# A change to a kernel

A Trainium2 kernel in raw Bass. Each change is traced through the code before it is run; then its result is given, and at the end why.

## The inputs

From the reference program:

~~~python
kernel_name = 'mk_macaron_d1_jaxref_r8_ac6f80'
~~~

The reference program's inputs, by name, type and shape:

~~~text
L0_attn_qkv: float32 [4, 1024, 128]
L0_attn_Wq: float32 [128, 128]
L0_attn_bq: float32 [128]
L0_attn_Wk: float32 [128, 32]
L0_attn_bk: float32 [32]
L0_attn_Wv: float32 [128, 32]
L0_attn_bv: float32 [32]
L0_attn_Wo: float32 [128, 128]
L0_attn_bo: float32 [128]
L0_attn_slopes: float32 [16]
L0_ffn_gate_w: float32 [8, 128]
L0_ffn_lb_bias: float32 [8]
L0_ffn_expert_gate_w: float32 [8, 64, 128]
L0_ffn_expert_up_w: float32 [8, 64, 128]
L0_ffn_expert_down_w: float32 [8, 128, 64]
L0_ffn_shared_gate_w: float32 [128, 128]
L0_ffn_shared_up_w: float32 [128, 128]
L0_ffn_shared_down_w: float32 [128, 128]
~~~

## The kernel

This version passes the check below. Parts that the changes do not touch are left out, as marked.

~~~python
from collections import namedtuple
from contextlib import ExitStack
import concourse.bass as bass
from concourse import mybir
F32 = mybir.dt.float32
BF16 = mybir.dt.bfloat16
ALU = mybir.AluOpType
ACT = mybir.ActivationFunctionType
AX = mybir.AxisListType
P = 128
BATCH, SEQ, DM = 4, 1024, 128
TILES = BATCH * SEQ // P
GT = 4
GN = GT * P
GROUPS = TILES // GT
HEADS, KVH, DH = 16, 4, 8
HPG = HEADS // KVH
# ... lines 18 to 23 stand in the diff
BIAS_ROWS = 15
PROD = 16
QPART = [0, 0, 0, 1, 1, 2]
KPART = [0, 1, 2, 0, 1, 0]
K1 = 96
WROW = 96
K2 = WROW + 2 * HPG
LOADS = 1 + len(QPART) + len(KPART)
HALF = 512
QT = HALF // P
STEPS = [(j, kt) for j in range(2) for kt in range(QT * (j + 1))]
NSTEP = len(STEPS)
NEXP = NSTEP * HPG
def pass1_pieces():
    out = []
    for t in range(SEQ // P):
        w = P * (t % QT + 1)
        per = {1: 4, 2: 2, 3: 1, 4: 1}[t % QT + 1]
# ... lines 42 to 46 left out
PIECES = pass1_pieces()
NP1 = len(PIECES)
FIRST_HALF = sum(t < QT for t, *_ in PIECES)
# ... lines 50 to 55 stand in the diff
W0_STEP = 9
FFN_SEMS = ("ve", "rs", "xn", "T", "xT", "gl", "lg", "sig", "sel", "mT", "mk", "G", "U", "sg", "h", "tot", "tops",
            "wds", "Y", "yT", "T2", "x", "ch_up", "ch_down", "ve2", "rs2", "xn2", "Tb", "xTb", "Q", "K", "V", "qf",
            "kf", "pt", "v", "dw0", "dw1", "out")
FfnSems = namedtuple("FfnSems", FFN_SEMS)
def after(eng, sem, value):
    if not isinstance(value, int) or value > 0:
        eng.wait_ge(sem, value)
class Chain:
    def __init__(self, eng, sem):
        self.eng, self.sem = eng, sem
        self.base, self.n = 0, 0
    def at(self, base):
        self.base, self.n = base, 0
    def link(self, ins):
# ... lines 71 to 76 stand in the diff
    body(2, 0, False, False)
    with eng.Fori(1, (GROUPS - 2) // 2) as r:
# ... lines 79 to 87 left out
def macaron(nc, dram, out):
    ctx = ExitStack()
    with ctx:
        def sb(name, shape, dt=F32):
            return ctx.enter_context(nc.sbuf_tensor(name, shape, dt))
        def sem(name):
            return ctx.enter_context(nc.semaphore(name))
# ... lines 95 to 101 stand in the diff
        ident = c128[:, 0:P]
        onehot = c128[:, 3 * P:3 * P + HPG]
        rank = c128[:, 3 * P + HPG:3 * P + HPG + EXPERTS]
        cb = sb("cb", [P, 3 * P], BF16)
        ident_b, mask_qk, mask_kq = cb[:, 0:P], cb[:, P:2 * P], cb[:, 2 * P:3 * P]
        krows = sb("krows", [BIAS_ROWS + 1, SEQ])
        qpos = sb("qpos", [HEADS, SEQ])
        esel_f = sb("esel_f", [EXPERTS, MT * P])
        esel = sb("esel", [EXPERTS, MT * P], BF16)
        ones = sb("ones", [P, P])
        mhalf = sb("mhalf", [P, GT])
        wg = sb("wg", [P, HT, P])
        wu = sb("wu", [P, HT, P])
        wd = sb("wd", [P, HT, P])
        wds = sb("wds", [P, HT, P])
        gate_w = sb("gate_w", [P, EXPERTS])
        lb = sb("lb", [P, EXPERTS])
        wq = sb("wq", [P, P])
        wkv = sb("wkv", [P, 2 * KVH * DH])
        wo = sb("wo", [P, P])
        bq = sb("bq", [P, 1])
        bqs = sb("bqs", [P, 1])
        bk = sb("bk", [KVH * DH, 1])
# ... lines 125 to 130 stand in the diff
        mv = sb("mv", [P, GT, 2])
        ve = sb("ve", [P, GT])
        rstd = sb("rstd", [P, GT])
        idle = sb("idle", [P, 2])
        xn = sb("xn", [P, GT, P])
        xnT = sb("xnT", [P, 2, GN])
        sg = sb("sg", [P, 2, GN])
        lg = sb("lg", [P, GT, EXPERTS])
        sc = sb("sc", [P, GT, EXPERTS])
        top = sb("top", [P, 8, GT])
        pick = sb("pick", [P, 6, GT, EXPERTS])
        routed = sb("routed", [P, TILES, 2, EXPERTS])
        unsel = sb("unsel", [P, GT, EXPERTS], BF16)
        maskT = sb("maskT", [EXPERTS, 2, GN], BF16)
# ... lines 145 to 147 left out
        yT = sb("yT", [P, 2, GN])
# ... lines 149 to 153 left out
        v_all = sb("v_all", [P, UNITS, SEQ // P, DH])
        qs = sb("qs", [P, 2, HPG, SEQ], BF16)
        ks = sb("ks", [P, 2, SEQ], BF16)
        vb = sb("vb", [P, 2, SEQ // P, 32])
# ... lines 158 to 196 stand in the diff
        block = ctx.enter_context(nc.Block())
        def xt(c):
            return x[:, bass.ds(c * GT, GT), :]
        def bank(b):
            return ps[:, b, :]
# ... lines 202 to 220 stand in the diff
                n = slice(half * GN, half * GN + GN)
                dw = f1.dw1 if half else f1.dw0
                sp.dma_start(q_scr[b, :, :, n], qp[:, par]).then_inc(dw, 16)
# ... lines 224 to 230 stand in the diff
                                 q_units[i, :, a, :].rearrange("(h d) n -> d h n", d=DH)).then_inc(s, 16)
                    sp.dma_start(ks[r:r + DH, par, :], k_units[i, :, b, :]).then_inc(s, 16)
            store_parts(0, 0, 0)
# ... lines 234 to 242 stand in the diff
                store_parts(2 * b, b, 0)
                store_parts(2 * b + 1, b, 1)
            sp.wait_ge(f1.dw0, 32 * BATCH)
            sp.wait_ge(f1.dw1, 32 * BATCH)
            sp.wait_ge(a_pv, NSTEP)
            load_stack(2, 0, 2)
            sp.wait_ge(a_pv, 2 * NSTEP)
            load_stack(3, 1, 3)
            with sp.Fori(1, BATCH) as b:
                for g in range(KVH):
                    sp.wait_ge(a_pv, NSTEP * (KVH * b + g - 1))
                    load_stack(KVH * b + g, g % 2, g)
            od = out.rearrange("(c t p) f -> c p t f", t=GT, p=P)
            with sp.Fori(0, GROUPS) as c:
                sp.wait_ge(f2.x, c + 1)
                sp.dma_start(od[c], xt(c)).then_inc(f2.out, 16)
            sp.wait_ge(f2.out, 16 * GROUPS)
        @block.gpsimd
# ... lines 261 to 272 stand in the diff
                    after(pool, xn_sem, c)
# ... lines 274 to 292 stand in the diff
                    after(act, f.U, HT * (c - 1))
                    act.activation(xnT[:, par, :], bank(0), copy).then_inc(f.xT, 1)
# ... lines 295 to 298 left out
                def mask_T(c, par):
                    act.wait_ge(f.mT, c + 1)
                    after(act, f.G, HT * (c - 1))
                    act.activation(maskT[:, par, :], ps[0:EXPERTS, 2, 0:GN // 2].bitcast(BF16), copy)\
                       .then_inc(f.mk, 1)
                def silu(c, i, n2):
                    act.wait_ge(f.G, HT * c + i + 1)
# ... lines 306 to 322 stand in the diff
                    act.wait_ge(f.Y, c + 1)
                    after(act, f.T2, c - 1)
                    act.activation(yT[:, par, :], bank(par), copy).then_inc(f.yT, 1)
                def qk(c):
# ... lines 327 to 331 left out
                    act.activation(kf[:, :], ps[0:KVH * DH, 6, :], ACT.Identity, bias=bk[:, 0:1]).then_inc(f.kf, 1)
                def body(c, par, first, last):
# ... lines 334 to 337 left out
                    if qkv:
                        act.wait_ge(f.Tb, c + 1)
                        after(act, f.V, c - 1)
                        act.activation(xnT[:, par, :], bank(4), copy).then_inc(f.xTb, 1)
                y_T(0, 0)
                over_groups(act, body)
# ... lines 344 to 359 stand in the diff
                    for s, (j, kt) in enumerate(STEPS):
                        lo = max(0, kt - QT * j) * P
                        after(act, a_pv, NSTEP * i + s - 2)
# ... lines 363 to 375 stand in the diff
                over_units(act, body)
                out_evac(UNITS - 1, 1)
            def out_proj():
                def body(c, par, first, last):
                    act.wait_ge(o_T, c + 1)
                    after(act, o_y, c - 1)
# ... lines 382 to 387 stand in the diff
            ffn_up(f2)
            ffn_down(f2, False)
# ... lines 390 to 425 stand in the diff
                    ins = dve.bn_stats(stats[:, t, :], x[:, c * GT + t, :])
                ch.link(ins)
                dve.memset(idle[:, 1:2], 0.0)
# ... lines 429 to 431 left out
                dve.tensor_scalar(ve[:, :], mv[:, :, 1], EPS, None, V.add).then_inc(s_ve, 1)
# ... lines 433 to 438 left out
            def ffn_up(f, load_sem):
                ch = Chain(dve, f.ch_up)
                LN_LINKS, TOP_LINKS = 2, 17
                def norm(c):
                    ch.at((LN_LINKS + TOP_LINKS) * c)
                    if load_sem is not None:
                        dve.wait_ge(load_sem, 16 * c + 16)
                    layer_norm(c, ch, f.ve, f.rs, f.T, f.xn)
                def logits(c):
# ... lines 448 to 476 stand in the diff
                    dve.tensor_tensor(w1, m1, den, V.mult)
                    ch.link(dve.tensor_tensor(w2, m2, den, V.mult))
# ... lines 479 to 505 stand in the diff
                ch.link(dve.scalar_tensor_tensor(out=wmean[:, 0, :], in0=t2[:, 0, :], scalar=0.5,
                                                 in1=wmean[:, 2, :], op0=V.mult, op1=V.mult))
# ... lines 508 to 513 left out
                dve.tensor_scalar(wds[:, MT, :], wd[:, MT, :], 0.5, None, V.mult).then_inc(f.wds, 1)
            def ffn_down(f, qkv):
                ch = Chain(dve, f.ch_down)
                LN_LINKS, SPLIT_LINKS = 2, 6
                LINKS = LN_LINKS + SPLIT_LINKS
                def split(src, rest, parts, done, ready, c):
# ... lines 520 to 523 left out
                    dve.tensor_tensor(parts[:, 2, :], rest, parts[:, 1, :], V.subtract).then_inc(done, 1)
# ... lines 525 to 529 left out
                def values(c, b, half):
                    vin = ps[:, 7, 0:GT * KVH * DH].rearrange("p (t g d) -> p g t d", t=GT, g=KVH)
                    vout = v_all[:, bass.ds(KVH * b, KVH), GT * half:GT * half + GT, :]
                    for t in range(GT):
                        ins = dve.tensor_tensor(vout[:, :, t, :], vin[:, :, t, :],
                                                bv[:, :].rearrange("p (g d) -> p g d", g=KVH), V.add)
                    ins.then_inc(f.v, 1)
                def body(c, par, first, last, b=None):
                    dve.wait_ge(f.T2, c + 1)
                    ins = dve.tensor_tensor(xt(c), xt(c),
# ... lines 540 to 566 left out
                values(GROUPS - 1, BATCH - 1, 1)
            def attention():
                ch = Chain(dve, a_ch)
# ... lines 570 to 626 stand in the diff
                ch = Chain(dve, o_ch)
                def gather(c, b, half, par):
                    after(dve, o_T, c - 1)
                    src = attn[:, bass.ds(KVH * b, KVH), GT * half:GT * half + GT, :]
                    dst = sg[:, par, :].rearrange("p (t g e) -> p g t e", t=GT, g=KVH)
# ... lines 632 to 634 left out
                def residual(c, par):
# ... lines 636 to 638 left out
                    dve.tensor_tensor(xt(c), xt(c), bo[:, None, :].broadcast_to([P, GT, P]), V.add).then_inc(o_x, 1)
                dve.wait_ge(a_on, 2 * UNITS)
# ... lines 641 to 646 left out
                    gather(2 * b + 3, b + 1, 1, 1)
# ... lines 648 to 654 stand in the diff
            out_proj()
# ... lines 656 to 658 left out
        def _(pe):
            def mm(o, l, r, start=True, stop=True):
                return pe.matmul(o, l, r, start=start, stop=stop, skip_group_check=True)
            def turn(src, b):
                for t in range(GT):
                    ins = pe.transpose(ps[:, b, t * P:(t + 1) * P], src(t), ident)
                return ins
            def ffn_up(f):
                def xn_T(c):
                    pe.wait_ge(f.xn, c + 1)
                    after(pe, f.xT, c)
                    turn(lambda t: xn[:, t, :], 0).then_inc(f.T, 1)
# ... lines 671 to 677 left out
                def mask_T(c):
                    pe.wait_ge(f.sel, c + 1)
                    after(pe, f.mk, c)
                    o = ps[0:EXPERTS, 2, 0:GN // 2].bitcast(BF16)
# ... lines 682 to 709 stand in the diff
                    .then_inc(f.tops, 1)
            def ffn_down(f, qkv):
# ... lines 712 to 716 left out
                def project(c, par):
                    pe.wait_ge(f.xTb, c + 1)
                    after(pe, f.qf, c)
                    mm(bank(5), wq[:, :], xnT[:, par, :]).then_inc(f.Q, 1)
                    after(pe, f.kf, c)
                    mm(ps[0:KVH * DH, 6, :], wkv[:, 0:KVH * DH], xnT[:, par, :]).then_inc(f.K, 1)
# ... lines 723 to 727 left out
                def body(c, par, first, last):
                    pe.wait_ge(f.yT, c + 1)
                    after(pe, f.x, c - 1)
                    turn(lambda t: yT[:, par, t * P:(t + 1) * P], 2 + par).then_inc(f.T2, 1)
# ... lines 732 to 735 left out
                    if qkv:
                        pe.wait_ge(f.xn2, c + 1)
                        after(pe, f.xTb, c)
                        turn(lambda t: xn[:, t, :], 4).then_inc(f.Tb, 1)
                pe.wait_ge(f.wds, 1)
                down(0, 0)
# ... lines 742 to 783 stand in the diff
                lo = max(0, kt - QT * j) * P
# ... lines 785 to 816 stand in the diff
                        if s == OT1_STEP and not first:
                            out_T(i - 1, 1)
                        if s == OT0_STEP:
# ... lines 820 to 827 stand in the diff
                def body(c, par, first, last):
                    pe.wait_ge(o_an, c + 1)
                    after(pe, o_aT, c - 1)
                    turn(lambda t: sg[:, par, t * P:(t + 1) * P], par).then_inc(o_T, 1)
                    pe.wait_ge(o_aT, c + 1)
                    after(pe, o_x, c - 1)
                    for t in range(GT):
# ... lines 835 to 844 stand in the diff
            ffn_up(f2)
            ffn_down(f2, False)
def kernel(L0_attn_qkv, L0_attn_Wq, L0_attn_bq, L0_attn_Wk, L0_attn_bk, L0_attn_Wv, L0_attn_bv, L0_attn_Wo,
# ... lines 848 to 854 left out
    at = np.arange(P)
    c128 = np.zeros((P, 3 * P + HPG + EXPERTS), np.float32)
# ... lines 857 to 863 left out
    krows = np.zeros((BIAS_ROWS + 1, SEQ), np.float32)
    for part in range(3):
# ... lines 866 to 868 left out
    esel = np.zeros((EXPERTS, MT, P), np.float32)
    for e in range(EXPERTS):
        esel[e, e // 2, (e % 2) * INTER:(e % 2) * INTER + INTER] = 2.0 ** 30
    def up(experts, shared):
        w = np.concatenate([arr(experts).reshape(EXPERTS * INTER, DM), arr(shared)], 0)
        return arr(w.T.reshape(DM, HT, P))
# ... lines 875 to 893 left out
    dram = {n: nc.dram_tensor(f"in_{n}", a.shape, F32, kind="ExternalInput").ap() for n, a in data.items()}
# ... lines 895 to 898 left out
~~~

## The check

Each version is built for the chip and then run in the instruction-level simulator with its race detector on. The run must end, and the outputs must be finite and agree with the reference within bounds. A version can fail by a data race, a semaphore race, a deadlock, NaN or inf, wrong values, a read of memory that it has not written, or a refusal by the build. The simulator fills memory that was never written with NaN and refuses most reads of bytes that still belong to an earlier tile.

## Change 1, to the kernel above

~~~diff
--- before.py
+++ after.py
@@ -18,6 +18,7 @@
 UNITS = BATCH * KVH
 EXPERTS, INTER = 8, 64
 HT = (EXPERTS * INTER + 2 * INTER) // P
+TILE_ORDER = [HT - 1, *range(HT - 1)]
 MT = EXPERTS * INTER // P
 EPS = 1e-5
 QSCALE = float(DH) ** -0.5
@@ -50,6 +51,9 @@
 PER_STEP = [0, 1, 2, 3, 4, 4, 4, 4, 4, 4, 4, 4]
 assert sum(PER_STEP) == NP1 and len(PER_STEP) == NSTEP and NP1 % 2 == 0 and NEXP % 3 == 0
 STEP_START = [sum(PER_STEP[:s]) for s in range(NSTEP)]
+RING, SBANK, OBANK = 3, 3, 7
+START_ITEMS = NP1 + 1
+UNIT_ITEMS = NP1 + 4
 W1_STEP = 1
 OT1_STEP = 2
 OT0_STEP = 7
@@ -71,6 +75,18 @@
         self.n += 1
         ins.then_inc(self.sem, 1)
         self.eng.wait_ge(self.sem, self.base + self.n)
+class Ring:
+    def __init__(self):
+        self.base, self.bank0, self.n = 0, 0, 0
+    def unit(self, i, first):
+        before = START_ITEMS if first else START_ITEMS - 1 + UNIT_ITEMS * i
+        self.base, self.n = before, 0
+        self.bank0 = (START_ITEMS if first else START_ITEMS - 1) % RING
+    def take(self):
+        at = self.bank0 + self.n, self.base + self.n
+        self.n += 1
+        return at[0] % RING, at[1]
+assert UNIT_ITEMS % RING == 0
 def over_groups(eng, body):
     body(0, 0, True, False)
     body(1, 1, False, False)
@@ -95,7 +111,7 @@
         ps = ctx.enter_context(nc.psum_tensor("ps", [P, 8, 512], F32))
         q_scr = nc.dram_tensor("q_scr", [BATCH, HEADS * DH, 3, SEQ], BF16, kind="Internal").ap()
         k_scr = nc.dram_tensor("k_scr", [BATCH, KVH * DH, 3, SEQ], BF16, kind="Internal").ap()
-        bias_scr = nc.dram_tensor("bias_scr", [KVH, BIAS_ROWS, HPG, SEQ], BF16, kind="Internal").ap()
+        bias_scr = nc.dram_tensor("bias_scr", [HEADS, BIAS_ROWS + 1, SEQ], BF16, kind="Internal").ap()
         q_units = q_scr.rearrange("b (g m) r n -> (b g) m r n", g=KVH)
         k_units = k_scr.rearrange("b (g m) r n -> (b g) m r n", g=KVH)
         c128 = sb("c128", [P, 3 * P + HPG + EXPERTS])
@@ -125,6 +141,7 @@
         bv = sb("bv", [P, KVH * DH])
         bo = sb("bo", [P, P])
         slope = sb("slope", [HEADS, 8])
+        sparts = sb("sparts", [HEADS, 3], BF16)
         x = sb("x", [P, TILES, P])
         h_all = sb("h_all", [P, GROUPS, HT, GN])
         stats = sb("stats", [P, GT, 6])
@@ -158,39 +175,48 @@
         mx = sb("mx", [P, 2, 2, QT, HPG])
         mm_ = sb("mm_", [P, QT, HPG])
         wb = sb("wb", [P, QT, 2 * HPG], BF16)
+        wt = sb("wt", [P, HALF], BF16)
         osb = sb("osb", [P, 2, HALF])
         rden = sb("rden", [P, QT, HPG])
         attn = sb("attn", [P, UNITS, SEQ // P, HPG * DH])
         pr = h_all[:, 0:3, 0:HPG, :]
-        bias_st = qs[0:HEADS, :, :, :].rearrange("p a h n -> p (a h) n")
-        w_loads = [(c128, "c128"), (krows, "krows"), (qpos, "qpos"), (esel_f, "esel"), (gate_w, "gate_w"),
-                   (lb, "lb"), (bq, "bq"), (bk, "bk"), (bv, "bv"), (bo, "bo"), (wg, "wg"), (wu, "wu"), (wd, "wd"),
-                   (wq, "wq"), (wkv, "wkv"), (wo, "wo")]
+        qs_rows = qs[0:HEADS, :, :, :].rearrange("p a h n -> p (a h) n")
+        at_rows = attn[0:HEADS, 0:UNITS // 2].rearrange("p u t e -> p (u t e)").bitcast(BF16)\
+            .rearrange("p (r n) -> p r n", n=SEQ)
+        bias_st = [qs_rows[:, 0:4, :], qs_rows[:, 4:8, :], at_rows]
+        bias_f = h_all[0:HEADS, GROUPS - 1, 0:2, :].rearrange("p a n -> p (a n)")
+        bias_r = h_all[0:HEADS, GROUPS - 1, 2:4, :].rearrange("p a n -> p (a n)")
+        small_loads = [(c128, "c128"), (gate_w, "gate_w"), (lb, "lb"), (esel_f, "esel"), (slope[:, 0:1], "slopes"),
+                       (qpos, "qpos")]
+        ffn_loads = [(wg, "wg"), (wu, "wu")]
+        late_loads = [(wd, "wd"), (krows, "krows"), (bq, "bq"), (bk, "bk"), (bv, "bv"), (bo, "bo"), (wq, "wq"),
+                      (wkv, "wkv"), (wo, "wo")]
+        s_small = sem("s_small")
         s_w = sem("s_w")
-        s_slope = sem("s_slope")
+        s_late = sem("s_late")
         s_x0 = sem("s_x0")
         s_init = sem("s_init")
         s_cb = sem("s_cb")
         s_bst = sem("s_bst")
         s_bdma = sem("s_bdma")
         s_dve = sem("s_dve")
-        s_kones = sem("s_kones")
+        s_zero = sem("s_zero")
+        s_kz = sem("s_kz")
         s_ks0 = sem("s_ks0")
         def ffn_sems(n):
             return FfnSems(*[sem(f"f{n}_{name}") for name in FFN_SEMS])
         f1, f2 = ffn_sems(1), ffn_sems(2)
         a_ld = [sem("a_ld0"), sem("a_ld1")]
         a_vb = sem("a_vb")
-        a_p1 = sem("a_p1")
-        a_rd = sem("a_rd")
+        a_in = sem("a_in")
+        a_out = sem("a_out")
         a_w = sem("a_w")
-        a_wT = sem("a_wT")
+        a_wc = sem("a_wc")
         a_wr = sem("a_wr")
         a_sc = sem("a_sc")
         a_ex = sem("a_ex")
         a_pv = sem("a_pv")
         a_ov = sem("a_ov")
-        a_oT = sem("a_oT")
         a_on = sem("a_on")
         a_ch = sem("a_ch")
         o_an, o_T, o_aT, o_y, o_x, o_ch = (sem(f"o_{n}") for n in ("an", "T", "aT", "y", "x", "ch"))
@@ -202,19 +228,24 @@
         @block.sync
         def _(sp):
             xd = dram["x"].rearrange("(c t p) f -> c p t f", t=GT, p=P)
+            def load(names, s):
+                for dst, name in names:
+                    sp.dma_start(dst[tuple(slice(None) for _ in dst.shape)], dram[name]).then_inc(s, 16)
             sp.dma_start(x[:, 0:GT, :], xd[0]).then_inc(s_x0, 16)
-            sp.dma_start(slope[:, 0:1], dram["slopes"]).then_inc(s_slope, 16)
-            for dst, name in w_loads:
-                sp.dma_start(dst[tuple(slice(None) for _ in dst.shape)], dram[name]).then_inc(s_w, 16)
+            load(small_loads, s_small)
+            load(ffn_loads, s_w)
             with sp.Fori(1, GROUPS) as c:
                 sp.wait_ge(s_x0, 16 * c)
                 sp.dma_start(xt(c), xd[c]).then_inc(s_x0, 16)
+            load(late_loads, s_late)
             for part in range(3):
                 sp.wait_ge(s_bst, part + 1)
-                for g in range(KVH):
-                    sp.dma_start(bias_scr[g, 5 * part:5 * part + 5].rearrange("r h n -> h r n"),
-                                 bias_st[HPG * g:HPG * g + HPG, 0:5, :]).then_inc(s_bdma, 16)
-                sp.wait_ge(s_bdma, 16 * KVH * (part + 1))
+                st = bias_st[part]
+                for row in (0, 1):
+                    sp.dma_start(bias_scr[:, 5 * part + row, :], st[:, 0, :]).then_inc(s_bdma, 16)
+                sp.dma_start(bias_scr[:, 5 * part + 2:5 * part + 5, :], st[:, 1:4, :]).then_inc(s_bdma, 16)
+            sp.dma_start(bias_scr[:, BIAS_ROWS, :], bias_st[2][:, 3, :]).then_inc(s_bdma, 16)
+            sp.wait_ge(s_bdma, 16 * 10)
             def store_parts(c, b, half):
                 sp.wait_ge(f1.pt, 2 * c + 2)
                 par = half
@@ -224,7 +255,8 @@
                 sp.dma_start(k_scr[b, :, :, n], kp[:, par]).then_inc(dw, 16)
             def load_stack(i, par, g):
                 s = a_ld[par]
-                sp.dma_start(qs[0:BIAS_ROWS, par, :, :], bias_scr[g]).then_inc(s, 16)
+                sp.dma_start(qs[0:BIAS_ROWS + 1, par, :, :],
+                             bias_scr[HPG * g:HPG * g + HPG].rearrange("h r n -> r h n")).then_inc(s, 16)
                 for n, (a, b) in enumerate(zip(QPART, KPART)):
                     r = PROD + DH * n
                     sp.dma_start(qs[r:r + DH, par, :, :],
@@ -234,9 +266,8 @@
             store_parts(1, 0, 1)
             sp.wait_ge(f1.dw0, 32)
             sp.wait_ge(f1.dw1, 32)
-            sp.wait_ge(s_init, 1)
-            sp.wait_ge(s_ks0, 2)
-            sp.wait_ge(s_kones, 1)
+            sp.wait_ge(s_zero, 1)
+            sp.wait_ge(s_ks0, 1)
             load_stack(0, 0, 0)
             load_stack(1, 1, 1)
             with sp.Fori(1, BATCH) as b:
@@ -261,12 +292,16 @@
         def _(pool):
             pool.memset(mhalf[:, :], -0.5)
             pool.memset(ones[:, :], 1.0)
-            pool.memset(ks[:, :, :], 0.0)
             pool.memset(vb[:, :, :, :], 0.0).then_inc(s_init, 1)
             pool.wait_ge(s_init, 1)
-            pool.memset(ks[WROW:P, :, :], 1.0).then_inc(s_kones, 1)
-            pool.wait_ge(s_kones, 1)
             pool.memset(vb[:, :, :, DH:DH + 1], 1.0).then_inc(s_init, 1)
+            def stack_constants():
+                pool.wait_ge(s_init, 2)
+                pool.memset(ks[:, :, :], 0.0).then_inc(s_kz, 1)
+                pool.wait_ge(s_kz, 1)
+                pool.memset(ks[WROW:P, :, :], 1.0)
+                pool.memset(qs[64:96, :, :, :], 0.0).then_inc(s_zero, 1)
+                pool.wait_ge(s_zero, 1)
             def rsqrt(ve_sem, xn_sem, rs_sem):
                 def body(c, par, first, last):
                     pool.wait_ge(ve_sem, c + 1)
@@ -274,19 +309,22 @@
                     pool.tensor_tensor(rstd[:, :], ve[:, :], mhalf[:, :], ALU.pow).then_inc(rs_sem, 1)
                 over_groups(pool, body)
             rsqrt(f1.ve, f1.xn, f1.rs)
+            stack_constants()
             rsqrt(f1.ve2, f1.xn2, f1.rs2)
             rsqrt(f2.ve, f2.xn, f2.rs)
         @block.scalar
         def _(act):
             copy = ACT.Copy
-            act.wait_ge(s_w, 16 * len(w_loads))
+            act.wait_ge(s_small, 16 * len(small_loads))
             act.activation(cb[:, :], c128[:, 0:3 * P], copy).then_inc(s_cb, 1)
             act.activation(esel[:, :], esel_f[:, :], copy).then_inc(s_cb, 1)
-            act.activation(bqs[:, :], bq[:, :], copy, scale=QSCALE).then_inc(s_cb, 1)
-            act.wait_ge(s_init, 1)
-            act.activation(ks[0:BIAS_ROWS + 1, 0, :], krows[:, :], copy)
-            act.activation(ks[0:BIAS_ROWS + 1, 1, :], krows[:, :], copy).then_inc(s_ks0, 1)
-            act.wait_ge(s_cb, 3)
+            def stack_constants():
+                act.wait_ge(s_late, 16 * len(late_loads))
+                act.activation(bqs[:, :], bq[:, :], copy, scale=QSCALE).then_inc(s_cb, 1)
+                act.wait_ge(s_zero, 1)
+                act.activation(ks[0:BIAS_ROWS + 1, 0, :], krows[:, :], copy)
+                act.activation(ks[0:BIAS_ROWS + 1, 1, :], krows[:, :], copy).then_inc(s_ks0, 1)
+                act.wait_ge(s_cb, 3)
             def ffn_up(f):
                 def xn_T(c, par):
                     act.wait_ge(f.T, c + 1)
@@ -306,17 +344,16 @@
                     after(act, f.h, HT * c + i - 1)
                     act.activation(sg[:, n2, :], bank(3 + n2), ACT.Silu).then_inc(f.sg, 1)
                 def body(c, par, first, last):
-                    for i in range(HT):
-                        silu(c, i, (par + i) % 2)
-                        if i == 0 and not last:
-                            xn_T(c + 1, 1 - par)
-                        if i == 2 and not last:
+                    for n in range(HT):
+                        silu(c, n, (par + n) % 2)
+                        if n == 0:
+                            mask_T(c, par)
+                            if not last:
+                                xn_T(c + 1, 1 - par)
+                        if n == 1 and not last:
                             sigmoid(c + 1)
-                    if not last:
-                        mask_T(c + 1, 1 - par)
                 xn_T(0, 0)
                 sigmoid(0)
-                mask_T(0, 0)
                 over_groups(act, body)
             def ffn_down(f, qkv):
                 def y_T(c, par):
@@ -344,16 +381,16 @@
                 if qkv:
                     qk(GROUPS - 1)
             def write_rows(i, par, j):
-                act.wait_ge(a_wT, 2 * i + j + 1)
+                act.wait_ge(a_wc, 2 * i + j + 1)
                 for h in range(HPG):
                     ins = act.activation(qs[WROW:K2, par, h, HALF * j:HALF * j + HALF],
-                                         ps[WROW:K2, 7, 0:HALF // 2].bitcast(BF16), copy,
+                                         wt[WROW:K2, :], copy,
                                          scale=onehot[WROW:K2, h:h + 1])
                 ins.then_inc(a_wr, 1)
             def out_evac(i, j):
                 act.wait_ge(a_pv, NSTEP * i + (QT if j == 0 else NSTEP))
-                after(act, a_oT, 2 * i + j - 1)
-                act.activation(osb[:, j, :], bank(5 + j), copy).then_inc(a_ov, 1)
+                after(act, a_on, 2 * i + j - 1)
+                act.activation(osb[:, j, :], bank(OBANK), copy).then_inc(a_ov, 1)
             def attention():
                 write_rows(0, 0, 0)
                 def body(i, par, first, last):
@@ -363,13 +400,13 @@
                         for h in range(HPG):
                             m = HPG * s + h
                             act.wait_ge(a_sc, NEXP * i + m + 1)
-                            act.activation(pr[:, s % 3, h, lo:HALF], ps[:, 2 + m % 3, lo:HALF], ACT.Exp)\
+                            act.activation(pr[:, s % 3, h, lo:HALF], ps[:, SBANK + m % 4, lo:HALF], ACT.Exp)\
                                .then_inc(a_ex, 1)
                         if s == 0 and not first:
                             out_evac(i - 1, 1)
                         if s == W1_STEP + 1:
                             write_rows(i, par, 1)
-                        if s == QT + 1:
+                        if s == QT:
                             out_evac(i, 0)
                         if s == W0_STEP + 1 and not last:
                             write_rows(i + 1, 1 - par, 0)
@@ -382,6 +419,7 @@
                     act.activation(yT[:, par, :], bank(par), copy).then_inc(o_aT, 1)
                 over_groups(act, body)
             ffn_up(f1)
+            stack_constants()
             ffn_down(f1, True)
             attention()
             out_proj()
@@ -390,36 +428,26 @@
         @block.vector
         def _(dve):
             V = ALU
-            def bias_rows():
+            def slope_parts():
                 ch = Chain(dve, s_dve)
-                dve.wait_ge(s_slope, 16)
-                dve.wait_ge(s_w, 16 * len(w_loads))
-                dve.wait_ge(s_init, 1)
-                sb16 = wb[0:HEADS, 0, 0:3]
+                dve.wait_ge(s_small, 16 * len(small_loads))
                 for part in range(3):
-                    ch.link(dve.tensor_copy(sb16[:, part:part + 1], slope[:, part:part + 1]))
+                    ch.link(dve.tensor_copy(sparts[:, part:part + 1], slope[:, part:part + 1]))
                     if part < 2:
                         ch.link(dve.tensor_tensor(slope[:, part + 1:part + 2], slope[:, part:part + 1],
-                                                  sb16[:, part:part + 1], V.subtract))
-                    ch.link(dve.tensor_scalar(slope[:, 4 + part:5 + part], sb16[:, part:part + 1], -1.0, None,
+                                                  sparts[:, part:part + 1], V.subtract))
+                    ch.link(dve.tensor_scalar(slope[:, 4 + part:5 + part], sparts[:, part:part + 1], -1.0, None,
                                               V.mult))
-                t, rest = yT[0:HEADS, :, :], xnT[0:HEADS, :, :]
-                tf = t.rearrange("p a n -> p (a n)")
-                rf = rest.rearrange("p a n -> p (a n)")
-                for part in range(3):
-                    if part:
-                        dve.wait_ge(s_bdma, 16 * KVH * part)
-                    ch.link(dve.tensor_scalar(tf, qpos[:, :], slope[:, 4 + part:5 + part], None, V.mult))
-                    ch.link(dve.tensor_copy(bias_st[:, 2, :], tf))
-                    ch.link(dve.tensor_tensor(rf, tf, bias_st[:, 2, :], V.subtract))
-                    ch.link(dve.tensor_copy(bias_st[:, 3, :], rf))
-                    ch.link(dve.tensor_tensor(bias_st[:, 4, :], rf, bias_st[:, 3, :], V.subtract))
-                    ch.link(dve.tensor_scalar(bias_st[:, 0, :], qpos[:, :], 0.0, slope[:, 4 + part:5 + part],
-                                              V.mult, V.subtract))
-                    dve.tensor_copy(bias_st[:, 1, :], bias_st[:, 0, :]).then_inc(s_bst, 1)
-                dve.wait_ge(s_bdma, 16 * KVH * 3)
-                dve.memset(qs[0:64, :, :, :], 0.0)
-                dve.memset(qs[64:96, :, :, :], 0.0).then_inc(s_ks0, 1)
+                return ch
+            def bias_rows(ch, part):
+                st = bias_st[part]
+                ch.link(dve.tensor_scalar(bias_f, qpos[:, :], slope[:, 4 + part:5 + part], None, V.mult))
+                ch.link(dve.tensor_copy(st[:, 1, :], bias_f))
+                ch.link(dve.tensor_tensor(bias_r, bias_f, st[:, 1, :], V.subtract))
+                ch.link(dve.tensor_copy(st[:, 2, :], bias_r))
+                ch.link(dve.tensor_tensor(st[:, 3, :], bias_r, st[:, 2, :], V.subtract))
+                dve.tensor_scalar(st[:, 0, :], qpos[:, :], 0.0, slope[:, 4 + part:5 + part],
+                                  V.mult, V.subtract).then_inc(s_bst, 1)
             def layer_norm(c, ch, s_ve, s_rs, s_T, s_xn):
                 dve.memset(idle[:, 0:1], 0.0)
                 for t in range(GT):
@@ -448,29 +476,30 @@
                     dve.wait_ge(f.gl, c + 1)
                     dve.tensor_tensor(lg[:, :, :], ps[:, 1, 0:GT * EXPERTS].rearrange("p (t e) -> p t e", t=GT),
                                       lb[:, None, :].broadcast_to([P, GT, EXPERTS]), V.add).then_inc(f.lg, 1)
-                def topk(c):
+                rk = rank[:, None, :].broadcast_to([P, GT, EXPERTS])
+                pick1, pick2, s2, eq, wt = (pick[:, n] for n in range(5))
+                m1, m2, r1, r2, den, w1, w2 = (top[:, n] for n in range(7))
+                def wide(a):
+                    return a[:, :, None].broadcast_to([P, GT, EXPERTS])
+                def first_max(scores, m, r, sel):
+                    ch.link(dve.tensor_reduce(m, scores, AX.X, V.max))
+                    ch.link(dve.tensor_tensor(eq, scores, wide(m), V.is_equal))
+                    ch.link(dve.tensor_tensor(eq, eq, rk, V.mult))
+                    ch.link(dve.tensor_reduce(r, eq, AX.X, V.max))
+                    ch.link(dve.tensor_tensor(sel, rk, wide(r), V.is_equal))
+                def top1(c):
                     ch.at((LN_LINKS + TOP_LINKS) * c + LN_LINKS)
                     dve.wait_ge(f.sig, c + 1)
-                    rk = rank[:, None, :].broadcast_to([P, GT, EXPERTS])
-                    def wide(a):
-                        return a[:, :, None].broadcast_to([P, GT, EXPERTS])
-                    pick1, pick2, s2, eq, wt = (pick[:, n] for n in range(5))
-                    m1, m2, r1, r2, den, w1, w2 = (top[:, n] for n in range(7))
-                    def first_max(scores, m, r, sel):
-                        ch.link(dve.tensor_reduce(m, scores, AX.X, V.max))
-                        ch.link(dve.tensor_tensor(eq, scores, wide(m), V.is_equal))
-                        ch.link(dve.tensor_tensor(eq, eq, rk, V.mult))
-                        ch.link(dve.tensor_reduce(r, eq, AX.X, V.max))
-                        ch.link(dve.tensor_tensor(sel, rk, wide(r), V.is_equal))
                     first_max(sc[:, :, :], m1, r1, pick1)
+                def top2(c):
                     ch.link(dve.scalar_tensor_tensor(out=s2, in0=pick1, scalar=-4.0, in1=sc[:, :, :],
                                                      op0=V.mult, op1=V.add))
                     first_max(s2, m2, r2, pick2)
-                    both = routed[:, bass.ds(c * GT, GT), 1, :]
                     after(dve, f.mT, c)
-                    dve.tensor_tensor(both, pick1, pick2, V.add)
                     dve.scalar_tensor_tensor(out=unsel[:, :, :], in0=pick1, scalar=-1.0, in1=pick2,
                                              op0=V.add, op1=V.add).then_inc(f.sel, 1)
+                def weights(c):
+                    dve.tensor_tensor(routed[:, bass.ds(c * GT, GT), 1, :], pick1, pick2, V.add)
                     ch.link(dve.tensor_tensor(den, m1, m2, V.add))
                     ch.link(dve.tensor_scalar(den, den, 1e-8, None, V.add))
                     ch.link(dve.reciprocal(den, den))
@@ -479,27 +508,31 @@
                     dve.tensor_tensor(wt, pick1, wide(w1), V.mult)
                     ch.link(dve.tensor_tensor(s2, pick2, wide(w2), V.mult))
                     ch.link(dve.tensor_tensor(routed[:, bass.ds(c * GT, GT), 0, :], wt, s2, V.add))
-                    assert ch.n == TOP_LINKS
-                def hidden(c, i, n2):
-                    dve.wait_ge(f.U, HT * c + i + 1)
-                    dve.wait_ge(f.sg, HT * c + i + 1)
-                    dve.tensor_tensor(h_all[:, c, i, :], bank(5 + n2), sg[:, n2, :], V.mult).then_inc(f.h, 1)
+                    assert ch.n == TOP_LINKS, ch.n
+                def hidden(c, n, tile, n2):
+                    dve.wait_ge(f.U, HT * c + n + 1)
+                    dve.wait_ge(f.sg, HT * c + n + 1)
+                    dve.tensor_tensor(h_all[:, c, tile, :], bank(5 + n2), sg[:, n2, :], V.mult).then_inc(f.h, 1)
                 def body(c, par, first, last):
                     if not last:
                         norm(c + 1)
-                    for i in range(HT):
-                        hidden(c, i, (par + i) % 2)
-                        if i == 2 and not last:
-                            logits(c + 1)
-                            topk(c + 1)
+                    for n, tile in enumerate(TILE_ORDER):
+                        hidden(c, n, tile, (par + n) % 2)
+                        if n and not last:
+                            (logits, top1, top2, weights)[n - 1](c + 1)
+                    if load_sem is not None and isinstance(c, int) and c < 3:
+                        bias_rows(slopes, c)
                 norm(0)
                 logits(0)
-                topk(0)
+                top1(0)
+                top2(0)
+                weights(0)
                 over_groups(dve, body)
                 ch.at((LN_LINKS + TOP_LINKS) * GROUPS)
                 dve.tensor_reduce(tot[:, :, :], routed[:, :, :, :].rearrange("p t w e -> p w e t"), AX.X, V.add)\
                    .then_inc(f.tot, 1)
                 dve.wait_ge(f.tops, 1)
+                dve.wait_ge(s_late, 16 * len(late_loads))
                 t2 = ps[:, 1, 0:2 * EXPERTS].rearrange("p (w e) -> p w e", w=2)
                 ch.link(dve.tensor_scalar(wmean[:, 1, :], t2[:, 1, :], 1.0, None, V.max))
                 ch.link(dve.reciprocal(wmean[:, 2, :], wmean[:, 1, :]))
@@ -570,57 +603,75 @@
                 def load_v(i, par):
                     after(dve, a_pv, NSTEP * (i - 1))
                     dve.tensor_copy(vb[:, par, :, 0:DH], v_all[:, i, :, :]).then_inc(a_vb, 1)
-                def reduce(i, n):
+                ring = Ring()
+                def reduce(n):
                     t, h, per, k0, w, diag = PIECES[n]
-                    dve.wait_ge(a_p1, NP1 * i + n + 1)
-                    src = ps[:, n % 2, 0:per * w].rearrange("p (h w) -> p h w", h=per)
+                    b, done = ring.take()
+                    dve.wait_ge(a_in, done + 1)
+                    src = ps[:, b, 0:per * w].rearrange("p (h w) -> p h w", h=per)
                     dve.tensor_reduce(mx[:, t // QT, 0 if diag else 1, t % QT, h:h + per], src, AX.X, V.max)\
-                       .then_inc(a_rd, 1)
-                def maxima(i, j):
-                    n = FIRST_HALF if j == 0 else NP1
-                    dve.wait_ge(a_rd, NP1 * i + n)
+                       .then_inc(a_out, 1)
+                    return done + 1
+                def rows_out(i, j):
+                    b, done = ring.take()
+                    dve.wait_ge(a_in, done + 1)
+                    after(dve, a_wr, 2 * i + j)
+                    dve.tensor_copy(wt[WROW:K2, :], ps[WROW:K2, b, 0:HALF // 2].bitcast(BF16)).then_inc(a_wc, 1)
+                    dve.wait_ge(a_wc, 2 * i + j + 1)
+                    dve.memset(idle[:, 0:1], 0.0).then_inc(a_out, 1)
+                def maxima(i, j, done):
+                    dve.wait_ge(a_out, done)
                     m = mx[:, 0, 0]
                     if j:
                         m = mm_[:, :, :]
                         ch.link(dve.tensor_tensor(m, mx[:, 1, 0], mx[:, 1, 1], V.max))
-                    after(dve, a_wT, 2 * i + j)
+                    after(dve, a_wc, 2 * i + j)
                     ch.link(dve.tensor_scalar(wb[:, :, 0:HPG], m, -1.0, None, V.mult))
                     dve.scalar_tensor_tensor(out=wb[:, :, HPG:2 * HPG], in0=m, scalar=-1.0, in1=wb[:, :, 0:HPG],
                                              op0=V.mult, op1=V.subtract).then_inc(a_w, 1)
                 def normalise(i, j):
+                    b, done = ring.take()
                     after(dve, a_on, 2 * i + j)
-                    dve.wait_ge(a_oT, 2 * i + j + 1)
-                    o = bank(5 + j).rearrange("p (t h e) -> p t h e", t=QT, h=HPG)
+                    dve.wait_ge(a_in, done + 1)
+                    o = bank(b).rearrange("p (t h e) -> p t h e", t=QT, h=HPG)
                     ch.link(dve.reciprocal(rden[:, :, :], o[:, :, :, DH]))
                     for t in range(QT):
                         ins = dve.tensor_tensor(
                             attn[:, i, QT * j + t, :].rearrange("p (h d) -> p h d", h=HPG), o[:, t, :, 0:DH],
                             rden[:, t, :, None].broadcast_to([P, HPG, DH]), V.mult)
                     ins.then_inc(a_on, 1)
-                CH_UNIT = 1 + 1 + 1 + 2
+                    dve.wait_ge(a_on, 2 * i + j + 1)
+                    dve.memset(idle[:, 0:1], 0.0).then_inc(a_out, 1)
                 load_v(0, 0)
                 for n in range(NP1):
-                    reduce(0, n)
+                    done = reduce(n)
                     if n == FIRST_HALF - 1:
-                        maxima(0, 0)
-                maxima(0, 1)
-                START = 3
+                        maxima(0, 0, done)
+                rows_out(0, 0)
+                maxima(0, 1, done)
+                START_LINKS = 3
+                UNIT_LINKS = 2 + 3
                 def body(i, par, first, last):
-                    ch.at(START + CH_UNIT * i - (0 if first else 1))
+                    ch.at(START_LINKS + UNIT_LINKS * i - (0 if first else 1))
+                    ring.unit(i, first)
                     if not last:
                         load_v(i + 1, 1 - par)
                     for s in range(NSTEP):
                         if not last:
                             for n in range(STEP_START[s], STEP_START[s] + PER_STEP[s]):
-                                reduce(i + 1, n)
+                                done = reduce(n)
                                 if n == FIRST_HALF - 1:
-                                    maxima(i + 1, 0)
+                                    maxima(i + 1, 0, done)
+                        if s == W1_STEP:
+                            rows_out(i, 1)
                         if s == OT1_STEP and not first:
                             normalise(i - 1, 1)
                         if s == OT0_STEP:
                             normalise(i, 0)
+                        if s == W0_STEP and not last:
+                            rows_out(i + 1, 0)
                     if not last:
-                        maxima(i + 1, 1)
+                        maxima(i + 1, 1, done)
                 over_units(dve, body)
                 normalise(UNITS - 1, 1)
             def out_proj():
@@ -648,7 +699,7 @@
                 residual(GROUPS - 2, 0)
                 residual(GROUPS - 1, 1)
                 dve.wait_ge(o_x, GROUPS)
-            bias_rows()
+            slopes = slope_parts()
             ffn_up(f1, s_x0)
             ffn_down(f1, True)
             attention()
@@ -682,28 +733,29 @@
                     for t in range(GT):
                         ins = pe.transpose(o[:, t * P:(t + 1) * P], unsel[:, t, :], ident_b)
                     ins.then_inc(f.mT, 1)
-                def up(c, i, n2, par):
-                    after(pe, f.sg, HT * c + i - 1)
-                    routed_tile = i < MT
-                    ins = mm(bank(3 + n2), wg[:, i, :], xnT[:, par, :], stop=not routed_tile)
+                def up(c, n, tile, n2, par):
+                    after(pe, f.sg, HT * c + n - 1)
+                    routed_tile = tile < MT
+                    ins = mm(bank(3 + n2), wg[:, tile, :], xnT[:, par, :], stop=not routed_tile)
                     if routed_tile:
-                        ins = mm(bank(3 + n2), esel[:, i * P:(i + 1) * P], maskT[:, par, :], start=False)
+                        ins = mm(bank(3 + n2), esel[:, tile * P:(tile + 1) * P], maskT[:, par, :], start=False)
                     ins.then_inc(f.G, 1)
-                    after(pe, f.h, HT * c + i - 1)
-                    mm(bank(5 + n2), wu[:, i, :], xnT[:, par, :]).then_inc(f.U, 1)
+                    after(pe, f.h, HT * c + n - 1)
+                    mm(bank(5 + n2), wu[:, tile, :], xnT[:, par, :]).then_inc(f.U, 1)
                 def body(c, par, first, last):
-                    pe.wait_ge(f.mk, c + 1)
-                    for i in range(HT):
-                        up(c, i, (par + i) % 2, par)
-                        if i == 0 and not last:
-                            xn_T(c + 1)
-                        if i == 2 and not last:
+                    for n, tile in enumerate(TILE_ORDER):
+                        if n == 1:
+                            pe.wait_ge(f.mk, c + 1)
+                        up(c, n, tile, (par + n) % 2, par)
+                        if n == 0:
+                            mask_T(c)
+                            if not last:
+                                xn_T(c + 1)
+                        if n == 1 and not last:
                             gate(c + 1, 1 - par)
-                    if not last:
-                        mask_T(c + 1)
                 xn_T(0)
                 gate(0, 0)
-                mask_T(0)
+                pe.wait_ge(s_w, 16 * len(ffn_loads))
                 over_groups(pe, body)
                 pe.wait_ge(f.tot, 1)
                 mm(ps[:, 1, 0:2 * EXPERTS], ones[:, :], tot[:, :, :].rearrange("p w e -> p (w e)"))\
@@ -742,42 +794,42 @@
                 over_groups(pe, body)
                 if qkv:
                     project(GROUPS - 1, 1)
-            def piece(i, n, par):
+            ring = Ring()
+            def slot():
+                b, done = ring.take()
+                after(pe, a_out, done - RING + 1)
+                return b
+            def piece(n, par):
                 t, h0, per, k0, w, diag = PIECES[n]
-                if n >= 2:
-                    pe.wait_ge(a_rd, NP1 * i + n - 1)
-                else:
-                    after(pe, a_rd, NP1 * i + n - 1)
+                b = slot()
                 for k in range(per):
-                    o = ps[:, n % 2, k * w:k * w + w]
-                    ins = mm(o, qs[0:K1, par, h0 + k, t * P:(t + 1) * P], ks[0:K1, par, k0:k0 + w], stop=not diag)
+                    ins = mm(ps[:, b, k * w:k * w + w], qs[0:K1, par, h0 + k, t * P:(t + 1) * P],
+                             ks[0:K1, par, k0:k0 + w], stop=not diag)
                     if diag:
-                        ins = mm(ps[:, n % 2, k * w + w - P:k * w + w], ident_b, mask_qk, start=False)
-                ins.then_inc(a_p1, 1)
+                        ins = mm(ps[:, b, k * w + w - P:k * w + w], ident_b, mask_qk, start=False)
+                ins.then_inc(a_in, 1)
             def maxima_T(i, j):
+                b = slot()
                 pe.wait_ge(a_w, 2 * i + j + 1)
-                after(pe, a_wr, 2 * i + j)
-                o = ps[WROW:K2, 7, 0:HALF // 2].bitcast(BF16)
+                o = ps[WROW:K2, b, 0:HALF // 2].bitcast(BF16)
                 for t in range(QT):
                     ins = pe.transpose(o[:, t * P:(t + 1) * P], wb[:, t, :], ident_b)
-                ins.then_inc(a_wT, 1)
+                ins.then_inc(a_in, 1)
             def out_T(i, j):
+                b = slot()
                 pe.wait_ge(a_ov, 2 * i + j + 1)
-                turn(lambda t: osb[:, j, t * P:(t + 1) * P], 5 + j).then_inc(a_oT, 1)
+                turn(lambda t: osb[:, j, t * P:(t + 1) * P], b).then_inc(a_in, 1)
             def score(i, s, h, par):
                 j, kt = STEPS[s]
                 m = HPG * s + h
                 lo = max(0, kt - QT * j) * P
                 diag = kt >= QT * j
-                if m >= 3:
-                    pe.wait_ge(a_ex, NEXP * i + m - 2)
-                else:
-                    after(pe, a_ex, NEXP * i + m - 2)
-                o = ps[:, 2 + m % 3, lo:HALF]
-                ins = mm(o, ks[0:K2, par, kt * P:(kt + 1) * P], qs[0:K2, par, h, HALF * j + lo:HALF * j + HALF],
-                         stop=not diag)
+                after(pe, a_ex, NEXP * i + m - 3)
+                b = SBANK + m % 4
+                ins = mm(ps[:, b, lo:HALF], ks[0:K2, par, kt * P:(kt + 1) * P],
+                         qs[0:K2, par, h, HALF * j + lo:HALF * j + HALF], stop=not diag)
                 if diag:
-                    ins = mm(ps[:, 2 + m % 3, lo:lo + P], ident_b, mask_kq, start=False)
+                    ins = mm(ps[:, b, lo:lo + P], ident_b, mask_kq, start=False)
                 ins.then_inc(a_sc, 1)
             def times_v(i, s, par):
                 j, kt = STEPS[s]
@@ -785,32 +837,39 @@
                 last = kt == QT * (j + 1) - 1
                 pe.wait_ge(a_ex, NEXP * i + HPG * (s + 1))
                 if kt == 0:
-                    after(pe, a_on, 2 * i + j - 1)
+                    after(pe, a_ov, 2 * i + j)
                 for h in range(HPG):
-                    ins = mm(ps[32 * h:32 * h + 32, 5 + j, lo:HALF], vb[:, par, kt, :], pr[:, s % 3, h, lo:HALF],
+                    ins = mm(ps[32 * h:32 * h + 32, OBANK, lo:HALF], vb[:, par, kt, :], pr[:, s % 3, h, lo:HALF],
                              start=(kt == 0), stop=last)
                 ins.then_inc(a_pv, 1)
             def attention():
+                def next_stack(i, par):
+                    pe.wait_ge(a_ld[1 - par], 8 * LOADS * (i + 3 if par else i + 2))
                 pe.wait_ge(a_ld[0], 16 * LOADS)
                 for n in range(NP1):
-                    piece(0, n, 0)
+                    piece(n, 0)
                 maxima_T(0, 0)
+                pe.wait_ge(a_wr, 1)
+                for h in range(HPG):
+                    score(0, 0, h, 0)
                 def body(i, par, first, last):
-                    pe.wait_ge(a_wr, 2 * i + 1)
+                    ring.unit(i, first)
                     pe.wait_ge(a_vb, i + 1)
-                    for h in range(HPG):
-                        score(i, 0, h, par)
                     for s in range(NSTEP):
                         todo = [] if last else list(range(STEP_START[s], STEP_START[s] + PER_STEP[s]))
                         if s + 1 == QT:
                             pe.wait_ge(a_wr, 2 * i + 2)
+                        if s + 1 == NSTEP and not last:
+                            pe.wait_ge(a_wr, 2 * i + 3)
                         if todo and todo[0] == 0:
                             next_stack(i, par)
                         for h in range(HPG):
                             if s + 1 < NSTEP:
                                 score(i, s + 1, h, par)
+                            elif not last:
+                                score(i + 1, 0, h, 1 - par)
                             if h < len(todo):
-                                piece(i + 1, todo[h], 1 - par)
+                                piece(todo[h], 1 - par)
                         times_v(i, s, par)
                         if s == W1_STEP:
                             maxima_T(i, 1)
@@ -820,8 +879,6 @@
                             out_T(i, 0)
                         if s == W0_STEP and not last:
                             maxima_T(i + 1, 0)
-                def next_stack(i, par):
-                    pe.wait_ge(a_ld[1 - par], 8 * LOADS * (i + 3 if par else i + 2))
                 over_units(pe, body)
                 out_T(UNITS - 1, 1)
             def out_proj():
@@ -835,10 +892,11 @@
                         ins = mm(ps[:, 2 + par, t * P:(t + 1) * P], yT[:, par, t * P:(t + 1) * P], wo[:, :])
                     ins.then_inc(o_y, 1)
                 over_groups(pe, body)
-            pe.wait_ge(s_w, 16 * len(w_loads))
-            pe.wait_ge(s_cb, 3)
+            pe.wait_ge(s_small, 16 * len(small_loads))
+            pe.wait_ge(s_cb, 2)
             pe.wait_ge(s_init, 2)
             ffn_up(f1)
+            pe.wait_ge(s_late, 16 * len(late_loads))
             ffn_down(f1, True)
             attention()
             out_proj()
~~~

### Trace

**Step 1, inventory.**
- Constants: `TILE_ORDER` = [4,0,1,2,3]; `RING=3` on banks 0-2; `SBANK=3` (banks 3-6); `OBANK=7`; class `Ring`.
- Buffers: `bias_scr` becomes [16,16,1024]; `sparts` and `wt` (1 KiB per partition) are new; `bias_st` lies over `qs` and `attn`; `bias_f`/`bias_r` lie over `h_all` group 7.
- Semaphores: `s_w` splits into `s_small`/`s_w`/`s_late`; `s_zero`, `s_kz`, `a_in`, `a_out`, `a_wc` arrive; `a_p1`, `a_rd`, `a_wT`, `a_oT`, `s_kones`, `s_slope` go.
- SP: load order, ten bias stores, `load_stack` source. Pool and ACT: `stack_constants` moves behind `ffn_up(f1)`.
- FFN: `mask_T` moves into its own group, and `topk` splits in three. Attention: ring, `rows_out`, score(i+1,0) issued early, output bank 7.

**Step 2, loads.** Who reads late data early? `bqs`, `bk` and `krows` on ACT follow `act.wait_ge(s_late, ...)`. `wd`, `bv` and `bo` on DVE follow the same wait before `wds`. `wq`, `wkv` and `wo` on PE follow its wait before `ffn_down`. `wg`/`wu` are first used after `pe.wait_ge(s_w, ...)`. `lb`, `rank` and `qpos` are covered by `slope_parts`. PE waits `s_cb` 2, and both increments precede the bqs one. Every wait on `s_small`, `s_w` and `s_late` is for a full total.

**Step 3, bias rows.** `isinstance(c, int) and c < 3`: the printed `body(2, 0, False, False)` precedes the Fori, so the static trips are c=0,1,2 and then the last, 7. Three parts are made. Chain: 8 links, then 5 per part, with absolute values on one straight line. `at_rows`: 8·8·32 = 2048 fp32 = 4096 bf16 = 4 rows, as needed. `bias_f` in group 7 is last read under a link, before hidden(7) on the same engine. Stores: 3·3+1 = 10, matching `16 * 10`. Rows 0,1 come from st 0 and rows 2-4 from st 1-3, the old contents. Row 15 of `qs` was zero and now holds a finite residue; `krows` starts as zeros of 16 rows, and five per part fill 15 (the fill lines are left out). The product is zero.

**Step 4, stack constants.** Pool: `ks` zero, wait, ones in 96:128, zeros in `qs[64:96]`, `s_zero`. ACT writes `ks[0:16]` after it. SP waits `s_zero`, `s_ks0` and all of `s_bdma` before `load_stack`. Rows 0-15 and 16-63 come from loads and 64-95 from Pool; 96-103 from `write_rows`. Every row below K2 is written. Pool waits only for `s_init` and its own semaphores, so no cycle arises.

**Step 5, FFN order.** Group c: PE up(n=0, tile 4, no mask), mask_T(c), xn_T(c+1), wait mk c+1, up(n=1), gate(c+1). ACT: silu 0, mask_T(c), xn_T(c+1), silu 1, sigmoid(c+1). DVE: norm(c+1), hidden 0, hidden 1, logits, hidden 2, top1, hidden 3, top2, hidden 4, weights. Can top2(c+1) overwrite `unsel` early? It waits mT ≥ c+1, which is mask_T(c). Can sigmoid(c+1) overwrite `sc` early? It needs lg c+2, issued after top2(c). For c=0 top2(0) is in the prologue; for c=7 mask_T still runs. Links: 5+6+6 = 17. Parity (c+n)%2 fits HT=5. `h_all` uses the tile index, matching `wg`, `wu` and `esel`. The local `wt` in `ffn_up` shadows the buffer only there.

**Step 6, ring counts.** Pieces: 11 + 11 + 16 = 38. The prologue takes 38 plus maxima_T(0,0) = 39. Unit 0 takes 38+3 = 41, reaching 80; `START_ITEMS - 1 + 42*1` = 80, bank 80%3 = 2 and `38 % 3` = 2. A middle unit takes 42. Unit 15 starts at 668 with rows, out_T(14,1), out_T(15,0), then out_T(15,1) from the same counter. DVE takes in the same order: reduces first, then W1, OT1, OT0, W0. Item k waits `a_out` ≥ k-2, so the bank's previous item k-3 is out. `rows_out` and `normalise` increment `a_out` only after their own reads completed (`a_wc`, `a_on` waits).

**Step 7, maxima rows.** `wt` is overwritten after `a_wr` ≥ 2i+j, the previous reader. `wb` is overwritten after `a_wc` ≥ 2i+j, which implies the transpose is complete. Unit i: rows_out(i,1) step 1, maxima(i+1,0) step 5 (piece 10), rows_out(i+1,0) step 9, maxima(i+1,1) at the end; the `a_w` waits 2i+2 and 2i+3 are met in order. Operands `ps[96:104]` to `wt[96:104]`: the Trainium skill's PSUM page allows VectorE reads of any dtype, and the write goes to SBUF. Chain: start 3, then 5 per unit less one for the first, as `body` says.

**Step 8, scores.** Score k uses bank 3+k%4 and waits `a_ex` ≥ k-3; 48%4 = 0. score(i+1,0) at step 11 waits `a_wr` 2i+3. ACT writes that at its step 10 from DVE step 9, which PE's own step 9 feeds. The stack was awaited at step 1 (`todo[0] == 0`). SP reloads a parity only after that parity's unit has finished its PV. `pr[s%3]` still waits `a_pv` s-2.

**Step 9, bank 7.** times_v with kt=0 waits `a_ov` ≥ 2i+j. For j=1 at step 4, ACT evacuates after step 4's exps, whose scores PE issued at step 3, and needs `a_pv` 12i+4 from step 3. No cycle. For j=0, ACT evacuates (i-1,1) after step 0's exps, whose scores PE issued in the previous unit. `osb[j]` reuse: `a_on` ≥ 2i+j-1 covers item 2i+j-2. Each head starts its own quadrant across all 512 columns.

**Step 10, phase boundary.** Does a piece in bank 2 meet DVE's read of T2(6)? PE has waited `f.xn2` ≥ 8 in body 7, which follows DVE's residual adds. Banks 3-6: scores follow `pe.wait_ge(a_wr, 1)`, behind ACT's qk(7). Bank 7: times_v follows `a_vb`, behind values(7). Y bank 1 was read before the yT wait. The return to out_proj passes `a_on` 2·UNITS.

**Step 11, space.** Growth is about 1 KiB. Some allocations are left out, so the total cannot be formed.

**Step 12, weighing.** No fault was found. The riskiest new access is the early score(0,0) and score(i+1,0) into banks 3-6 with row data from `wt`; the `a_wr` waits close it. Residual doubt lies in the unseen space total and in the left-out lines. The forecast is a pass.

Verdict before the run: it passes the check (chance of passing: 85 in 100).

### Result

The version passed the check.

## Why change 1 passed

A near version failed with a data race:

~~~text
RaceCondition: Single-core race (core 0)
READ(wd) without proper synchronization with prior op WRITE(wd) that updates s_late to 16, but this READ only waited on s_late >= 0. The prior op is SDMA packets on HWDGE queue of SP (qSPDynamicHW) engines 0,1,2,3,4,5,6,7,8,9,10,11,12,13,14,15 (#16 on engine 0).
Prior Instruction I-84 :  SP DMACopy out=[dt.float32@wd_set:[[640, 128], [1, 640]]] in=[dt.float32@in_wd_set:[[640, 128], [1, 640]]] queue=qSPDynamicHW mode=Copy oob_is_err=True cce_op=AluOpType.bypass single_packet=False ant_dge_precooked=True  update:S[s_late]+=16
[cut]
~~~

From that version to this one:

~~~diff
--- before.py
+++ after.py
@@ -533,4 +533,5 @@
                    .then_inc(f.tot, 1)
                 dve.wait_ge(f.tops, 1)
+                dve.wait_ge(s_late, 16 * len(late_loads))
                 t2 = ps[:, 1, 0:2 * EXPERTS].rearrange("p (w e) -> p w e", w=2)
                 ch.link(dve.tensor_scalar(wmean[:, 1, :], t2[:, 1, :], 1.0, None, V.max))
@@ -647,6 +648,6 @@
                     if n == FIRST_HALF - 1:
                         maxima(0, 0, done)
+                rows_out(0, 0)
                 maxima(0, 1, done)
-                rows_out(0, 0)
                 START_LINKS = 3
                 UNIT_LINKS = 2 + 3
~~~

The easiest place to break is the split of one load semaphore into three. `wd` moved into `late_loads`, which SP issues after all the `x` loads. Of the load semaphores, DVE waits before its `s_late` wait only for `s_small` at the start and `s_x0` in each group. Its last printed wait on another engine before that, `dve.wait_ge(f.tops, 1)`, comes from PE, which of the load semaphores had itself waited only for `s_small` and `s_w` by then. None of these says anything about `wd`. `dve.wait_ge(s_late, 16 * len(late_loads))` supplies the missing order before `wds` is made from `wd`.

The near version lacks that line. Its message names the SP load that raises `s_late` to 16 and a read of `wd` that "only waited on s_late >= 0". The reading instruction is cut; likely it is DVE scaling `wd` into `wds`. The message shows that the read lacked a wait on the load's semaphore; the Trainium skill's DMA page adds that only the full completion count shows that data landed.

The other differing lines guard a second place. `maxima(0, 1, done)` waits for `a_wc` of at least 1, and only `rows_out(0, 0)` gives that increment, on the same engine. With the order reversed DVE would wait for its own later instruction. The race was reported first, so that hang is not run. Here `rows_out(0, 0)` stands first, matching PE's `maxima_T(0, 0)` after the pieces.

The trace in hindsight. The forecast was right. Step 2 decided it: it asks who reads late data early and closes `wd` with DVE's `s_late` wait before `wds`. Step 12 nevertheless ranks the early scores as the riskiest access and does not return to `wd`. Step 7 follows the `a_wc` wait only in the unit loop; it never tests the prologue order of `rows_out(0, 0)` and `maxima(0, 1, done)`, although step 6 counts 39 start items. The recount agrees: 38 pieces, 39, 80, 668, 17 links, 10 stores. Steps 3, 5, 6 and 10 rest partly on left-out lines of `over_groups`, `sigmoid`, `pass1_pieces` and the bodies, and on left-out calls of `values`. The pass settles the doubt about space for this build and the ordering in the simulator, not behaviour on the chip.

To carry over. When one load semaphore is split by need, list each engine's first read of every moved tensor and find that engine's wait on the new semaphore. When a wait on a same-engine increment is added, check the prologue order as well as the loop.
